# Graph attention by sorted prefix sums, then adjacency propagation, with pre-norms

A Trainium2 kernel in Tile, and a series of changes to it. Each change is traced through the code, then its result is given.

Each of the 32 batches is cut into steps that `at` places on a time line with `T = 80.0` between batches, so several batches overlap. The list is sorted by time and called under `tc.manual_schedule()`, which gives every engine its instructions in that order. Layer 0 ranks the 1024 query scores, scatters value rows to DRAM in rank order, and forms prefix and suffix sums with triangular matmuls over nine blocks; a gather then picks one row of sums per node. Layer 1 reloads `x`, adds the attention result, normalizes again and multiplies by the squared adjacency before storing. Rotating SBUF, PSUM and DRAM slots join the steps, and a tile takes its slot at its first write.

## The reference

~~~python
import numpy as np
import jax
import jax.numpy as jnp
def _softmax(x, axis=-1):
    return jax.nn.softmax(x, axis=axis)
def _gelu(x):
    return jax.nn.gelu(x, approximate=True)
def _silu(x):
    return jax.nn.silu(x)
def _sigmoid(x):
    return jax.nn.sigmoid(x)
def _layernorm(x, axis=-1, eps=1e-5):
    m = jnp.mean(x, axis=axis, keepdims=True)
    v = jnp.var(x, axis=axis, keepdims=True)
    return (x - m) / jnp.sqrt(v + eps)
def _scatter_add(tgt, idx, src, axis=0):
    return tgt.at[idx].add(src)
def _segment_sum(src, seg, n):
    return jax.ops.segment_sum(src, seg, n)
kernel_name = 'mk_adj_preln_d2_adj_1024_4aee23'
def setup_inputs(seed: int = 0):
    np.random.seed(seed)
    _w = jnp.asarray
    def _rec_inputs():
        import jax
        import jax.numpy as jnp
        _gk = jax.random.key(seed)
        x = -0.0003929 + 0.9999 * jax.random.normal(jax.random.fold_in(_gk, 1), (32, 512, 1024), jnp.float32)
        _a = jax.random.bernoulli(jax.random.fold_in(_gk, 2), 0.015625, (512, 512))
        _a = jnp.logical_or(_a, jnp.swapaxes(_a, -1, -2))
        _a = jnp.logical_or(_a, jnp.eye(512, dtype=bool))
        _af = _a.astype(jnp.float32)
        _af = _af * jax.random.uniform(jax.random.fold_in(_gk, 3), (512, 512), jnp.float32, 0.05, 0.198159)
        adj = _af
        return x, adj
    x, adj = _rec_inputs()
    def _L0_gnn_setup():
        import jax, jax.numpy as jnp
        import numpy as np
        NEG_SLOPE = 0.01
        key = jax.random.key(seed)
        k1, k2, k3, k4, k5 = jax.random.split(key, 5)
        B, C, N, O = (32, 512, 1024, 512)
        x = jax.random.normal(k1, (B, C, N), dtype=jnp.float32)
        wq = jax.random.normal(k2, (C,), dtype=jnp.float32) * (1.0 / np.sqrt(C))
        wk = jax.random.normal(k3, (C,), dtype=jnp.float32) * (1.0 / np.sqrt(C))
        wm = jax.random.normal(k4, (O, C), dtype=jnp.float32) * (1.0 / np.sqrt(C))
        bm = jax.random.normal(k5, (O,), dtype=jnp.float32) * 0.01
        return {'x': x, 'wq': wq, 'wk': wk, 'wm': wm, 'bm': bm}
    _L0_gnn_all = _L0_gnn_setup()
    _L0_gnn_in = {k: v for k, v in _L0_gnn_all.items() if k in ('wq', 'wk', 'bm', )}
    del _L0_gnn_all
    def _L1_gnn_setup():
        import jax, jax.numpy as jnp
        import numpy as np
        DIM = 199
        K_HOP = 3
        def _khop_support(n, k):
            A = np.eye(n, dtype=np.float64)
            idx = np.arange(n)
            A[idx, (idx + 1) % n] = 1.0
            A[(idx + 1) % n, idx] = 1.0
            S = np.linalg.matrix_power(A, k)
            return (S > 0).astype(np.float32)
        key = jax.random.key(seed)
        kx, kk = jax.random.split(key)
        batch, n, f = (256, DIM, 1024)
        x = jax.random.normal(kx, (batch, n, f), dtype=jnp.float32)
        support = jnp.asarray(_khop_support(n, K_HOP))
        limit = float(np.sqrt(6.0 / (n + n)))
        kernel = jax.random.uniform(kk, (n, n), minval=-limit, maxval=limit, dtype=jnp.float32)
        bias = jnp.zeros((f,), dtype=jnp.float32)
        return {'x': x, 'support': support, 'kernel': kernel, 'bias': bias}
    _L1_gnn_all = _L1_gnn_setup()
    _L1_gnn_in = {k: v for k, v in _L1_gnn_all.items() if k in ('bias', )}
    del _L1_gnn_all
    return {
        "x": x,
        "adj": adj,
        "L0_gnn_wq": _L0_gnn_in["wq"],
        "L0_gnn_wk": _L0_gnn_in["wk"],
        "L0_gnn_bm": _L0_gnn_in["bm"],
        "L1_gnn_bias": _L1_gnn_in["bias"],
    }
def reference(x, adj, L0_gnn_wq, L0_gnn_wk, L0_gnn_bm, L1_gnn_bias):
    import jax
    import jax.numpy as jnp
    def _L0_gnn_ref(x, wq, wk, wm, bm):
        import jax, jax.numpy as jnp
        import numpy as np
        NEG_SLOPE = 0.01
        q = jnp.einsum('c,bcn->bn', wq, x)
        k = jnp.einsum('c,bcn->bn', wk, x)
        scores = q[:, None, :] + k[:, :, None]
        scores = jnp.where(scores > 0, scores, NEG_SLOPE * scores)
        att = jax.nn.softmax(scores, axis=-1)
        agg = jnp.einsum('bcn,bmn->bcm', x, att)
        out = jnp.einsum('oc,bcm->bom', wm, agg) + bm[None, :, None]
        return jax.nn.relu(out)
    def _L1_gnn_ref(x, support, kernel, bias):
        import jax, jax.numpy as jnp
        import numpy as np
        DIM = 199
        K_HOP = 3
        def _khop_support(n, k):
            A = np.eye(n, dtype=np.float64)
            idx = np.arange(n)
            A[idx, (idx + 1) % n] = 1.0
            A[(idx + 1) % n, idx] = 1.0
            S = np.linalg.matrix_power(A, k)
            return (S > 0).astype(np.float32)
        W = support * kernel
        out = jnp.einsum('bnf,nm->bmf', x, W)
        out = out + bias
        return out
    h = jnp.maximum(_layernorm(x, axis=-1), 0.0)
    x = x + _L0_gnn_ref(h, L0_gnn_wq, L0_gnn_wk, adj, L0_gnn_bm)
    h = jnp.maximum(_layernorm(x, axis=-1), 0.0)
    x = x + _L1_gnn_ref(h, adj, adj, L1_gnn_bias)
    return x
~~~

## The kernel

This version passes the check below.

~~~python
from contextlib import ExitStack
import concourse.bass as bass
import concourse.tile as tile
from concourse import mybir
from concourse.bass import ts
from concourse.masks import make_identity, make_lower_triangular, make_upper_triangular
from concourse._compat import with_exitstack
F32 = mybir.dt.float32
BF16 = mybir.dt.bfloat16
U32 = mybir.dt.uint32
AF = mybir.ActivationFunctionType
ALU = mybir.AluOpType
AX = mybir.AxisListType
P = 128
HALF = 512
SLOPE = 0.01
EPS = 1e-5
DATA = 126
SPLIT = 31
QUAD = 32
ROUND = 12582912.0
FAR = -1.0e30
ORDER = (4, 3, 5, 2, 6, 1, 7, 0, 8)
@with_exitstack
def kernel_body(
    ctx: ExitStack,
    tc: tile.TileContext,
    x: bass.AP,
    adj: bass.AP,
    wq: bass.AP,
    wk: bass.AP,
    bm: bass.AP,
    bias: bass.AP,
    out: bass.AP,
):
    nc = tc.nc
    B, C, N = x.shape
    NC = C // P
    NN = N // P
    NH = N // HALF
    NB = N // DATA + 1
    NQ = N * QUAD // P
    W = C + 1
    const = ctx.enter_context(tc.tile_pool(name="const", bufs=1))
    xp = ctx.enter_context(tc.tile_pool(name="xp", bufs=5))
    yp = ctx.enter_context(tc.tile_pool(name="yp", bufs=7))
    hp = ctx.enter_context(tc.tile_pool(name="hp", bufs=NC))
    vp = ctx.enter_context(tc.tile_pool(name="vp", bufs=5))
    vsp = ctx.enter_context(tc.tile_pool(name="vsp", bufs=5))
    tp = ctx.enter_context(tc.tile_pool(name="tp", bufs=4))
    gp = ctx.enter_context(tc.tile_pool(name="gp", bufs=2))
    wp = ctx.enter_context(tc.tile_pool(name="wp", bufs=1))
    sp = ctx.enter_context(tc.tile_pool(name="sp", bufs=2))
    dr = ctx.enter_context(tc.tile_pool(name="dr", bufs=1, space=bass.MemoryType.DRAM))
    ps = ctx.enter_context(tc.tile_pool(name="ps", bufs=2, space=bass.MemoryType.PSUM))
    ps_s = ctx.enter_context(tc.tile_pool(name="ps_s", bufs=1, space=bass.MemoryType.PSUM))
    adjn = gp.tile([P, NC, C], F32, tag="G", name="adjn")
    nc.sync.dma_start(adjn, adj.rearrange("(r p) c -> p r c", p=P))
    wqk = const.tile([P, NC, QUAD], F32, name="wqk")
    nc.vector.memset(wqk, 0.0)
    nc.scalar.dma_start(wqk[:, :, 0], wq.rearrange("(c p) -> p c", p=P))
    nc.scalar.dma_start(wqk[:, :, 1], wk.rearrange("(c p) -> p c", p=P))
    bm_sb = const.tile([P, NC], F32, name="bm_sb")
    nc.scalar.dma_start(bm_sb, bm.rearrange("(c p) -> p c", p=P))
    bias_sb = const.tile([P, N], F32, name="bias_sb")
    nc.scalar.dma_start(bias_sb, bias.partition_broadcast(P))
    ident = const.tile([P, P], F32, name="ident")
    make_identity(nc, ident)
    before = const.tile([P, P], F32, name="before")
    make_lower_triangular(nc, before, diag=False)
    mask_b = const.tile([P, P], F32, name="mask_b")
    make_upper_triangular(nc, mask_b, diag=False)
    nc.vector.memset(mask_b[:, 0:1], 1.0)
    mask_a = const.tile([P, P], F32, name="mask_a")
    make_lower_triangular(nc, mask_a, diag=True)
    nc.vector.memset(mask_a[:, 32:33], 1.0)
    ones = const.tile([P, P], F32, name="ones")
    nc.vector.memset(ones, 1.0)
    eps_sb = const.tile([P, 1], F32, name="eps_sb")
    nc.vector.memset(eps_sb, EPS)
    nbm = const.tile([P, NC], F32, name="nbm")
    nc.vector.tensor_scalar(nbm, bm_sb, -1.0, None, ALU.mult)
    vds = [dr.tile([NB * P, W], F32, name=f"vd_{i}") for i in range(2)]
    tds = [dr.tile([NB * P, 2 * W], F32, name=f"td_{i}") for i in range(2)]
    qds = [dr.tile([P // QUAD, NQ], F32, name=f"qd_{i}") for i in range(2)]
    pad = vp.tile([P, W], F32, tag="v", name="pad")
    nc.vector.memset(pad, 0.0)
    nc.vector.memset(pad[:, C : C + 1], FAR)
    for i in range(2):
        for h in range(NB):
            nc.sync.dma_start(vds[i][ts(h, P), :], pad)
    wmT = const.tile([P, NC, C], F32, name="wmT")
    for c in range(NC):
        pt = ps.tile([P, HALF], F32, tag="mm", name=f"pt_{c}")
        for o in range(NC):
            nc.tensor.transpose(pt[:, ts(o, P)], adjn[:, o, ts(c, P)], ident)
        nc.vector.tensor_copy(wmT[:, c, :], pt)
    wsq = const.tile([P, NC, C], F32, name="wsq")
    nc.gpsimd.tensor_tensor(wsq, adjn, adjn, ALU.mult)
    steps = []
    def at(t, f, *args):
        steps.append((t, len(steps), f, args))
    class Batch:
        pass
    def load(s, c):
        t = xp.tile([P, N], F32, tag="x", name=f"x_{s.b}_{c}")
        nc.sync.dma_start(t, x[s.b, ts(c, P), :])
        s.x[c] = t
    def reload(s, c):
        t = yp.tile([P, N], F32, tag="y", name=f"y_{s.b}_{c}")
        nc.sync.dma_start(t, x[s.b, ts(c, P), :])
        s.x[c] = t
    def shift(s, c):
        nc.gpsimd.tensor_scalar(s.x[c], s.x[c], bm_sb[:, c : c + 1], 1.0, ALU.add, ALU.mult)
    def stats(s, layer, c):
        if c == 0:
            s.mv = sp.tile([P, NC, 2], F32, tag=f"mv{layer}", name=f"mv{layer}_{s.b}")
        st = sp.tile([P, NH, 6], F32, tag=f"st{layer}", name=f"st{layer}_{s.b}_{c}")
        for i in range(NH):
            nc.vector.bn_stats(st[:, i, :], s.x[c][:, ts(i, HALF)])
        nc.vector.bn_aggr(s.mv[:, c, :], st.rearrange("p i s -> p (i s)"))
    def norm(s, layer):
        std = sp.tile([P, NC], F32, tag=f"std{layer}", name=f"std{layer}_{s.b}")
        nc.scalar.activation(std, s.mv[:, :, 1], AF.Sqrt, bias=eps_sb)
        s.rstd = sp.tile([P, NC], F32, tag=f"rstd{layer}", name=f"rstd{layer}_{s.b}")
        nc.vector.reciprocal(s.rstd, std)
        s.nmr = sp.tile([P, NC], F32, tag=f"nmr{layer}", name=f"nmr{layer}_{s.b}")
        nc.vector.scalar_tensor_tensor(s.nmr, s.mv[:, :, 0], -1.0, s.rstd, ALU.mult, ALU.mult)
        s.h = []
    def relu(s, layer, c):
        h = hp.tile(
            [P, N], F32, tag=f"h{layer}", name=f"h{layer}_{s.b}_{c}", bufs=NC + 1 - layer
        )
        nc.scalar.activation(
            h, s.x[c], AF.Relu, bias=s.nmr[:, c : c + 1], scale=s.rstd[:, c : c + 1]
        )
        s.h.append(h)
        if layer == 1:
            nc.gpsimd.tensor_tensor(s.x[c], s.x[c], bias_sb, ALU.add)
    def scores(s):
        pq = ps_s.tile([P, NQ], F32, tag="small", name=f"pq_{s.b}")
        for c in range(NC):
            for g in range(P // QUAD):
                nc.tensor.matmul(
                    pq[ts(g, QUAD), :], wqk[:, c, :], s.h[c][:, ts(g, NQ)],
                    start=(c == 0), stop=(c == NC - 1),
                )
        s.qr = sp.tile([P, NQ], F32, tag="qr", name=f"qr_{s.b}", bufs=1)
        nc.vector.tensor_copy(s.qr, pq)
        qd = qds[s.b % 2]
        nc.sync.dma_start(qd, s.qr[0:P:QUAD, :])
        s.qrow = wp.tile([P, N], F32, tag="qrow", name=f"qrow_{s.b}")
        nc.sync.dma_start(s.qrow, qd.rearrange("g n -> (g n)").partition_broadcast(P))
    def columns(s):
        pr = ps_s.tile([P, NQ // P, P], F32, tag="small", name=f"pr_{s.b}")
        for i in range(NQ // P):
            nc.tensor.transpose(pr[:, i, :], s.qr[:, ts(i, P)], ident)
        s.qk = sp.tile([P, 2, NN], F32, tag="qk", name=f"qk_{s.b}")
        for t in range(2):
            nc.vector.tensor_copy(
                s.qk[:, t, :].rearrange("p (g i) -> p g i", i=NQ // P),
                pr.rearrange("p i (g r) -> p g i r", r=QUAD)[:, :, :, t],
            )
    def factors(s):
        qmax = sp.tile([P, 1], F32, tag="qmax", name=f"qmax_{s.b}")
        nc.vector.tensor_reduce(qmax, s.qrow, AX.X, ALU.max)
        s.nq = sp.tile([P, 2], F32, tag="nq", name=f"nq_{s.b}")
        nc.vector.tensor_scalar(s.nq[:, 0:1], qmax, -1.0, None, ALU.mult)
        nc.vector.tensor_scalar(s.nq[:, 1:2], qmax, -SLOPE, None, ALU.mult)
        top = sp.tile([P, NN], F32, tag="top", name=f"top_{s.b}")
        nc.vector.tensor_scalar(top, s.qk[:, 1, :], qmax, 0.0, ALU.add, ALU.max)
        s.B = sp.tile([P, NN], F32, tag="B", name=f"B_{s.b}", bufs=4)
        nc.scalar.activation(s.B, top, AF.Exp, scale=SLOPE - 1.0)
        s.cnt = sp.tile([P, 3, NN], F32, tag="cnt", name=f"cnt_{s.b}")
        s.sgn = sp.tile([P, NN], F32, tag="sgn", name=f"sgn_{s.b}")
    def rank(s, j):
        qc = s.qk[:, 0, j : j + 1]
        junk = wp.tile([P, N], BF16, tag="junk", name=f"junk_{s.b}_{j}")
        first = 0.0
        if j:
            nc.vector.tensor_scalar(
                junk[:, 0 : j * P], s.qrow[:, 0 : j * P], qc, None, ALU.is_le, ALU.add,
                accum_out=s.cnt[:, 0, j : j + 1],
            )
            first = s.cnt[:, 0, j : j + 1]
        nc.vector.tensor_scalar(
            junk[:, j * P :], s.qrow[:, j * P :], qc, first, ALU.is_lt, ALU.add,
            accum_out=s.cnt[:, 1, j : j + 1],
        )
        nc.vector.scalar_tensor_tensor(
            junk[:, ts(j, P)], s.qrow[:, ts(j, P)], qc, before, ALU.is_equal, ALU.mult,
            accum_out=s.cnt[:, 2, j : j + 1],
        )
    def low(s, j):
        junk = wp.tile([P, N], BF16, tag="junk2", name=f"junk2_{s.b}_{j}")
        nc.scalar.activation(
            junk, s.qrow, AF.Sign, bias=s.qk[:, 1, j : j + 1], accum_out=s.sgn[:, j : j + 1]
        )
    def rows_of(rk, name, b):
        t = sp.tile([P, NN], F32, tag="it", name=f"it{name}_{b}")
        nc.vector.tensor_scalar(
            t, rk, 1.0 / DATA, 0.5 / DATA - 0.5, ALU.mult, ALU.add
        )
        nc.vector.tensor_scalar(t, t, ROUND, -ROUND, ALU.add, ALU.add)
        g = sp.tile([P, NN], F32, tag="ig", name=f"ig{name}_{b}")
        nc.vector.scalar_tensor_tensor(g, t, -float(DATA), rk, ALU.mult, ALU.add)
        nc.vector.tensor_scalar(g, g, SPLIT - 0.5, 1.0, ALU.is_gt, ALU.add)
        nc.vector.scalar_tensor_tensor(t, t, 2.0, rk, ALU.mult, ALU.add)
        idx = sp.tile([P, NN], U32, tag=f"idx{name}", name=f"idx{name}_{b}", bufs=3)
        nc.vector.tensor_tensor(idx, t, g, ALU.add)
        return idx
    def to_rows(s):
        rk = sp.tile([P, NN], F32, tag="rk", name=f"rk_{s.b}")
        nc.vector.tensor_tensor(rk, s.cnt[:, 1, :], s.cnt[:, 2, :], ALU.add)
        s.idx = rows_of(rk, "q", s.b)
    def from_rows(s):
        rk = sp.tile([P, NN], F32, tag="rk2", name=f"rk2_{s.b}")
        nc.vector.tensor_scalar(rk, s.sgn, -0.5, N / 2.0, ALU.mult, ALU.add)
        nc.vector.tensor_scalar(rk, rk, ROUND, -ROUND, ALU.add, ALU.add)
        s.idg = rows_of(rk, "r", s.b)
    def value(s, j):
        pv = ps.tile([P, HALF], F32, tag="mm", name=f"pv_{s.b}_{j}")
        for c in range(NC):
            nc.tensor.matmul(
                pv, s.h[c][:, ts(j, P)], wmT[:, c, :], start=(c == 0), stop=(c == NC - 1)
            )
        s.pv[j] = pv
    def spread(s, j):
        v = vp.tile([P, W], F32, tag="v", name=f"v_{s.b}_{j}")
        nc.gpsimd.tensor_copy(v[:, C:W], s.qk[:, 0, j : j + 1])
        nc.scalar.copy(v[:, 0:C], s.pv.pop(j))
        s.v[j] = v
    def scatter(s, j):
        nc.gpsimd.indirect_dma_start(
            vds[s.b % 2][:, :], bass.IndirectOffsetOnAxis(ap=s.idx[:, j : j + 1], axis=0),
            s.v.pop(j)[:, :], None,
        )
    def fetch(s):
        for i in range(0, NB, 3):
            t = vsp.tile([P, 3, W], F32, tag="vs", name=f"vs_{s.b}_{i}")
            for n in range(3):
                h = ORDER[i + n]
                s.vs[h] = t[:, n, :]
                nc.sync.dma_start(t[:, n, :], vds[s.b % 2][ts(h, P), :])
            s.vq.append(t[:, :, C])
    def weights(s):
        s.w = sp.tile([P, 2, NB], F32, tag="w", name=f"w_{s.b}")
        q = sp.tile([P, NB], F32, tag="q", name=f"q_{s.b}")
        for i, t in enumerate(s.vq):
            for n in range(3):
                h = ORDER[3 * i + n]
                nc.vector.tensor_copy(q[:, h : h + 1], t[:, n : n + 1])
        nc.scalar.activation(s.w[:, 0, :], q, AF.Exp, bias=s.nq[:, 0:1])
        nc.scalar.activation(s.w[:, 1, :], q, AF.Exp, bias=s.nq[:, 1:2], scale=SLOPE)
        e = sp.tile([P, 2, NB], F32, tag="e", name=f"e_{s.b}")
        nc.vector.memset(e, 0.0)
        for h in range(NB - 2, -1, -1):
            nc.vector.tensor_tensor(
                e[:, 0, h : h + 1], e[:, 0, h + 1 : h + 2], s.w[:, 0, h + 1 : h + 2], ALU.add
            )
        for h in range(1, NB):
            nc.vector.tensor_tensor(
                e[:, 1, h : h + 1], e[:, 1, h - 1 : h], s.w[:, 1, h - 1 : h], ALU.add
            )
        pd = ps_s.tile([P, 2, NB], F32, tag="small", name=f"pd_{s.b}")
        for k, mask in enumerate((mask_a, mask_b)):
            nc.tensor.matmul(pd[:, k, :], mask, s.w[:, k, :], start=True, stop=False)
            nc.tensor.matmul(pd[:, k, :], ones, e[:, k, :], start=False, stop=True)
        s.den = sp.tile([P, 2, NB], F32, tag="den", name=f"den_{s.b}")
        nc.vector.tensor_copy(s.den, pd)
        nc.gpsimd.memset(s.vs[NB - 1][32:33, 0:C], 0.0)
        nc.gpsimd.memset(s.vs[0][0:1, 0:C], 0.0)
    def stationary(s, i):
        s.sm[i] = []
        for k, (mask, h, row) in enumerate(((mask_a, NB - 1 - i, 32), (mask_b, i, 0))):
            m = sp.tile([P, P], F32, tag="sm", name=f"sm_{s.b}_{i}_{k}", bufs=6)
            nc.vector.tensor_scalar(
                m, mask, s.w[:, k, h : h + 1], ident[:, row : row + 1], ALU.mult, ALU.add
            )
            s.sm[i].append(m)
    def scan(s, i):
        s.pt[i] = []
        for k, h in enumerate((NB - 1 - i, i)):
            p = ps.tile([P, C], F32, tag="sc", name=f"sc_{s.b}_{i}_{k}", bufs=3)
            nc.tensor.matmul(p, s.sm[i][k], s.vs[h][:, 0:C], start=True, stop=True)
            s.pt[i].append(p)
        s.sm.pop(i)
    def sums(s, i):
        for k, h in enumerate((NB - 1 - i, i)):
            t = tp.tile([P, W], F32, tag="t", name=f"t_{s.b}_{i}_{k}")
            nc.scalar.copy(t[:, 0:C], s.pt[i][k])
            if i < NB - 1:
                row, to = (32, h - 1) if k == 0 else (0, h + 1)
                nc.gpsimd.tensor_copy(s.vs[to][row : row + 1, 0:C], t[row : row + 1, 0:C])
            nc.gpsimd.tensor_copy(t[:, C:W], s.den[:, k, h : h + 1])
            nc.sync.dma_start(tds[s.b % 2][ts(h, P), k * W : (k + 1) * W], t)
        s.pt.pop(i)
    def gather(s, j):
        if j % 4 == 0:
            s.g[j // 4] = gp.tile([P, 4, 2 * W], F32, tag="G", name=f"g_{s.b}_{j // 4}")
        nc.gpsimd.indirect_dma_start(
            s.g[j // 4][:, j % 4, :], None,
            tds[s.b % 2][:, :], bass.IndirectOffsetOnAxis(ap=s.idg[:, j : j + 1], axis=0),
        )
    def share(s, i):
        g = s.g[i]
        bb = s.B[:, 4 * i : 4 * i + 4]
        den = sp.tile([P, 4], F32, tag="dn", name=f"dn_{s.b}_{i}")
        nc.vector.tensor_tensor(den, g[:, :, 2 * W - 1], bb, ALU.mult)
        nc.vector.tensor_tensor(den, den, g[:, :, W - 1], ALU.add)
        rd = sp.tile([P, 2, 4], F32, tag="rd", name=f"rd_{s.b}_{i}")
        nc.vector.reciprocal(rd[:, 0, :], den)
        nc.vector.tensor_tensor(rd[:, 1, :], rd[:, 0, :], bb, ALU.mult)
        s.r[i] = []
        for j in range(4):
            r = g[:, j, 0:C]
            nc.scalar.mul(r, g[:, j, 0:C], rd[:, 0, j : j + 1])
            nc.vector.scalar_tensor_tensor(
                r, g[:, j, W : W + C], rd[:, 1, j : j + 1], r, ALU.mult, ALU.add
            )
            s.r[i].append(r)
    def turn(s, i, o):
        pt = ps.tile([P, HALF], F32, tag="tr", name=f"tr_{s.b}_{i}_{o}")
        for j in range(4):
            nc.tensor.transpose(pt[:, ts(j, P)], s.r[i][j][:, ts(o, P)], ident)
        xh = s.x[o][:, ts(i, HALF)]
        nc.vector.scalar_tensor_tensor(xh, pt, nbm[:, o : o + 1], xh, ALU.max, ALU.add)
    def propagate(s, c, i):
        pg = ps.tile([P, HALF], F32, tag="mm", name=f"pg_{s.b}_{c}_{i}")
        for r in range(NC):
            nc.tensor.matmul(
                pg, wsq[:, r, ts(c, P)], s.h[r][:, ts(i, HALF)],
                start=(r == 0), stop=(r == NC - 1),
            )
        s.pg[c, i] = pg
    def finish(s, c, i):
        xh = s.x[c][:, ts(i, HALF)]
        nc.vector.tensor_tensor(xh, xh, s.pg.pop((c, i)), ALU.add)
        if i == NH - 1:
            nc.sync.dma_start(out[s.b, ts(c, P), :], s.x[c])
    T = 80.0
    for b in range(B):
        s = Batch()
        s.b, s.pv, s.v, s.sm, s.pt, s.g, s.r, s.pg = b, {}, {}, {}, {}, {}, {}, {}
        s.x, s.vs, s.vq = {}, {}, []
        t0 = b * T
        for c in range(NC):
            at(t0 - 44 + 2.6 * c, load, s, c)
            at(t0 - 24 + 3.2 * c, stats, s, 0, c)
            at(t0 + 38 + 2.6 * c, relu, s, 0, c)
        at(t0 - 10, norm, s, 0)
        at(t0 + 51, scores, s)
        at(t0 + 54, columns, s)
        at(t0 + 70, factors, s)
        for j in range(NN):
            at(t0 + 72 + 4 * j, rank, s, j)
            at(t0 + 72 + 4 * j, low, s, j)
            at(t0 + 86 + 4.4 * j, value, s, j)
            at(t0 + 90.5 + 4.4 * j, spread, s, j)
            at(t0 + 108 + max(1.6 * j, 4.4 * j - 15), scatter, s, j)
        at(t0 + 104, to_rows, s)
        at(t0 + 106, from_rows, s)
        at(t0 + 183, fetch, s)
        at(t0 + 208, weights, s)
        for i in range(NB):
            at(t0 + 211 + 7.6 * i, stationary, s, i)
            at(t0 + 218 + 7.6 * i, scan, s, i)
            at(t0 + 220 + 7.6 * i, sums, s, i)
        for j in range(NN):
            at(t0 + 296 + 1.5 * j, gather, s, j)
        for c in range(NC):
            at(t0 + 290 + 4 * c, reload, s, c)
            at(t0 + 307 + 3 * c, shift, s, c)
        for i in range(2):
            at(t0 + 320 + 9 * i, share, s, i)
            for o in range(NC):
                at(t0 + 326 + 9 * i + 1.5 * o, turn, s, i, o)
        for c in range(NC):
            at(t0 + 336 + 3 * c, stats, s, 1, c)
            at(t0 + 350 + 2.6 * c, relu, s, 1, c)
        at(t0 + 348, norm, s, 1)
        for c in range(NC):
            for i in range(NH):
                u = 2 * c + i
                at(t0 + 362 + 4.4 * u, propagate, s, c, i)
                at(t0 + 366 + 4.4 * u, finish, s, c, i)
    steps.sort(key=lambda e: e[:2])
    with tc.manual_schedule():
        for _, _, f, args in steps:
            f(*args)
_INS = ["x", "adj", "L0_gnn_wq", "L0_gnn_wk", "L0_gnn_bm", "L1_gnn_bias"]
def kernel(**inputs):
    import numpy as _np
    import concourse.bacc as _bacc
    import concourse.tile as _tile
    from concourse import mybir as _mybir
    from concourse.bass_utils import run_bass_kernel_spmd as _run
    nc = _bacc.Bacc("TRN2", target_bir_lowering=False, num_devices=1)
    arrays, args = {}, []
    for name in _INS:
        a = _np.ascontiguousarray(inputs[name])
        arrays[f"in_{name}_dram"] = a
        args.append(
            nc.dram_tensor(f"in_{name}_dram", a.shape, _mybir.dt.from_np(a.dtype), kind="ExternalInput").ap()
        )
    shape = inputs["x"].shape
    args.append(nc.dram_tensor("out_0_dram", shape, _mybir.dt.float32, kind="ExternalOutput").ap())
    with _tile.TileContext(nc) as tc:
        kernel_body(tc, *args)
    r = _run(nc, [arrays], core_ids=[0])
    return r.results[0]["out_0_dram"]
~~~

## The check

Each version is built for the chip and then run in the instruction-level simulator with its race detector on. The run must end, and the outputs must be finite and agree with the reference within bounds. A version can fail by a data race (a PSUM bank conflict among them), a semaphore race, a deadlock, NaN or inf, wrong values, a read of memory that it has not written, or a refusal by the build. The simulator fills memory that was never written with NaN and refuses most reads of bytes that still belong to an earlier tile. Tile gives a tile its slot at its first write; tiles of one tag take their slots in the order in which the code first writes them, while other ready work may be reordered; a deadlock over slots is found when the kernel is built.

## Change 1, to the kernel above

~~~diff
--- before.py
+++ after.py
@@ -102,10 +102,12 @@
         steps.append((t, len(steps), f, args))
     class Batch:
         pass
-    def load(s, c):
-        t = xp.tile([P, N], F32, tag="x", name=f"x_{s.b}_{c}")
-        nc.sync.dma_start(t, x[s.b, ts(c, P), :])
-        s.x[c] = t
+    def load(s):
+        s.x = []
+        for c in range(NC):
+            t = xp.tile([P, N], F32, tag="x", name=f"x_{s.b}_{c}")
+            nc.sync.dma_start(t, x[s.b, ts(c, P), :])
+            s.x.append(t)
     def reload(s, c):
         t = yp.tile([P, N], F32, tag="y", name=f"y_{s.b}_{c}")
         nc.sync.dma_start(t, x[s.b, ts(c, P), :])
@@ -342,48 +344,48 @@
     for b in range(B):
         s = Batch()
         s.b, s.pv, s.v, s.sm, s.pt, s.g, s.r, s.pg = b, {}, {}, {}, {}, {}, {}, {}
-        s.x, s.vs, s.vq = {}, {}, []
+        s.vs, s.vq = {}, []
         t0 = b * T
-        for c in range(NC):
-            at(t0 - 44 + 2.6 * c, load, s, c)
-            at(t0 - 24 + 3.2 * c, stats, s, 0, c)
-            at(t0 + 38 + 2.6 * c, relu, s, 0, c)
-        at(t0 - 10, norm, s, 0)
-        at(t0 + 51, scores, s)
-        at(t0 + 54, columns, s)
-        at(t0 + 70, factors, s)
+        at(t0 - 18, load, s)
+        for c in range(NC):
+            at(t0 + 0 + 3 * c, stats, s, 0, c)
+            at(t0 + 32 + 2.6 * c, relu, s, 0, c)
+        at(t0 + 16, norm, s, 0)
+        at(t0 + 45, scores, s)
+        at(t0 + 48, columns, s)
+        at(t0 + 66, factors, s)
         for j in range(NN):
-            at(t0 + 72 + 4 * j, rank, s, j)
-            at(t0 + 72 + 4 * j, low, s, j)
-            at(t0 + 86 + 4.4 * j, value, s, j)
-            at(t0 + 90.5 + 4.4 * j, spread, s, j)
-            at(t0 + 108 + max(1.6 * j, 4.4 * j - 15), scatter, s, j)
-        at(t0 + 104, to_rows, s)
-        at(t0 + 106, from_rows, s)
-        at(t0 + 183, fetch, s)
-        at(t0 + 208, weights, s)
+            at(t0 + 67 + 3.2 * j, rank, s, j)
+            at(t0 + 67 + 3.2 * j, low, s, j)
+            at(t0 + 80 + 4.4 * j, value, s, j)
+            at(t0 + 84.5 + 4.4 * j, spread, s, j)
+            at(t0 + 96 + max(1.5 * j, 4.4 * j - 9), scatter, s, j)
+        at(t0 + 93, to_rows, s)
+        at(t0 + 95, from_rows, s)
+        at(t0 + 125, fetch, s)
+        at(t0 + 150, weights, s)
         for i in range(NB):
-            at(t0 + 211 + 7.6 * i, stationary, s, i)
-            at(t0 + 218 + 7.6 * i, scan, s, i)
-            at(t0 + 220 + 7.6 * i, sums, s, i)
+            at(t0 + 153 + 8.2 * i, stationary, s, i)
+            at(t0 + 160 + 8.2 * i, scan, s, i)
+            at(t0 + 162 + 8.2 * i, sums, s, i)
         for j in range(NN):
-            at(t0 + 296 + 1.5 * j, gather, s, j)
-        for c in range(NC):
-            at(t0 + 290 + 4 * c, reload, s, c)
-            at(t0 + 307 + 3 * c, shift, s, c)
+            at(t0 + 240 + 1.5 * j, gather, s, j)
+        for c in range(NC):
+            at(t0 + 232 + 4 * c, reload, s, c)
+            at(t0 + 250 + 3 * c, shift, s, c)
         for i in range(2):
-            at(t0 + 320 + 9 * i, share, s, i)
+            at(t0 + 260 + 9 * i, share, s, i)
             for o in range(NC):
-                at(t0 + 326 + 9 * i + 1.5 * o, turn, s, i, o)
-        for c in range(NC):
-            at(t0 + 336 + 3 * c, stats, s, 1, c)
-            at(t0 + 350 + 2.6 * c, relu, s, 1, c)
-        at(t0 + 348, norm, s, 1)
+                at(t0 + 265 + 9 * i + 1.5 * o, turn, s, i, o)
+        for c in range(NC):
+            at(t0 + 276 + 3 * c, stats, s, 1, c)
+            at(t0 + 290 + 2.6 * c, relu, s, 1, c)
+        at(t0 + 288, norm, s, 1)
         for c in range(NC):
             for i in range(NH):
                 u = 2 * c + i
-                at(t0 + 362 + 4.4 * u, propagate, s, c, i)
-                at(t0 + 366 + 4.4 * u, finish, s, c, i)
+                at(t0 + 302 + 4.4 * u, propagate, s, c, i)
+                at(t0 + 306 + 4.4 * u, finish, s, c, i)
     steps.sort(key=lambda e: e[:2])
     with tc.manual_schedule():
         for _, _, f, args in steps:
~~~

The change turns `load` into one step that fetches all four `x` tiles and moves most steps of a batch to new times, mostly earlier. Two things are to be checked: whether the two `mm` slots always come free when `value`/`spread` of one batch interleave with `propagate`/`finish` of another, and whether the five `vs` slots cover `fetch` while the previous batch's `scan` and `sums` still use theirs.

Times here count from one batch's `t0`. `value` j stands at 80 + 4.4j and its reader `spread` at 84.5 + 4.4j; the batch three earlier has `propagate` u at 62 + 4.4u and `finish` at 66 + 4.4u. From 83.6 the list has `finish` 4, `propagate` 5 at 84.0, `value` 1 at 84.4. There `value` 0 and `propagate` 5 fill both `mm` slots and TensorE waits. The next entries, at 84.5, are a `gather` whose stores stand at 67.6, and `spread` 0, whose `nc.scalar.copy` reads matmuls from 80. The release needs only earlier entries. `value` 2 (88.8) and 3 (93.2) are followed directly by their releasing `spread` at 88.9 and 93.3, and `finish` 7 at 96.8 ends the overlap.

`fetch` writes three `vs` tiles, holding blocks 4,3,5, then 2,6,1, then 7,0,8. `scan` i reads blocks 8−i and i, so the first tile is last read by `scan` 5 at 201. The next batch's `fetch` stands at 205: two old tiles plus three new ones make five, which the five slots hold.

Verdict: it passes the check.

Result: the version passed the check.

## Change 2, on top of change 1

~~~diff
--- before.py
+++ after.py
@@ -171,7 +171,7 @@
         nc.vector.tensor_scalar(s.nq[:, 1:2], qmax, -SLOPE, None, ALU.mult)
         top = sp.tile([P, NN], F32, tag="top", name=f"top_{s.b}")
         nc.vector.tensor_scalar(top, s.qk[:, 1, :], qmax, 0.0, ALU.add, ALU.max)
-        s.B = sp.tile([P, NN], F32, tag="B", name=f"B_{s.b}", bufs=4)
+        s.B = sp.tile([P, NN], F32, tag="B", name=f"B_{s.b}")
         nc.scalar.activation(s.B, top, AF.Exp, scale=SLOPE - 1.0)
         s.cnt = sp.tile([P, 3, NN], F32, tag="cnt", name=f"cnt_{s.b}")
         s.sgn = sp.tile([P, NN], F32, tag="sgn", name=f"sgn_{s.b}")
~~~

The change drops `bufs=4` from the `B` tile in `factors`, so the tag takes the two slots of pool `sp`. Two things are to be checked: whether both `share` steps of a batch can finish reading `s.B` before `factors` two batches later must write its slot, and whether the `sums` copies feeding `gather` can proceed while that `nc.scalar.activation` waits.

`factors` stands at `t0 + 66`, and `share`, which reads `bb` from `s.B`, at `t0 + 260` and `t0 + 269`. On the common time line `factors` of batches 0, 1 and 2 falls at 66, 146 and 226; `share` of batch 0 falls at 260 and 269, of batch 1 at 340 and 349. At 226 the tiles of batches 0 and 1 hold both slots, so batch 2's write waits for readers placed later in the list.

That write is a ScalarE activation, and the Trainium skill, "PSUM — Partial Sum Buffer", states that ScalarE's queue is strict FIFO. `sums` i stands at 162 + 8.2i: for batch 0, i = 7 is ahead at 219.4, but i = 8 is behind at 227.6. Its `nc.scalar.copy(t[:, 0:C], s.pt[i][k])` cannot start, so its stores to blocks 0 and 8 of `tds` never issue.

`gather` of batch 0 reads `tds[s.b % 2][:, :]`, every block, and waits for those stores. `share` needs `g` before it can read `bb`. Batch 0's slot therefore waits on copies queued behind the very activation that waits for the slot.

Verdict: it deadlocks.

Result: the version deadlocked.

~~~text
DeadlockException: Deadlock detected!
Tile B_2_953 (needed by I-954, InstActivation from kernel.py::175) is waiting for a slot of tag 'B' of pool 'sp' (bufs=2); all of that tag's slots are held by B_0_265, B_1_513.
If the tiles on a line above must be live at the same time, raise bufs= for their tag or give some of them another tag.
  line 410, in kernel: with _tile.TileContext(nc) as tc:
~~~

## Change 3, to the kernel above

~~~diff
--- before.py
+++ after.py
@@ -169,7 +169,7 @@
         nc.vector.tensor_scalar(s.nq[:, 1:2], qmax, -SLOPE, None, ALU.mult)
         top = sp.tile([P, NN], F32, tag="top", name=f"top_{s.b}")
         nc.vector.tensor_scalar(top, s.qk[:, 1, :], qmax, 0.0, ALU.add, ALU.max)
-        s.B = sp.tile([P, NN], F32, tag="B", name=f"B_{s.b}", bufs=4)
+        s.B = sp.tile([P, NN], F32, tag="B", name=f"B_{s.b}")
         nc.scalar.activation(s.B, top, AF.Exp, scale=SLOPE - 1.0)
         s.cnt = sp.tile([P, 3, NN], F32, tag="cnt", name=f"cnt_{s.b}")
         s.sgn = sp.tile([P, NN], F32, tag="sgn", name=f"sgn_{s.b}")
@@ -206,7 +206,7 @@
         nc.vector.scalar_tensor_tensor(g, t, -float(DATA), rk, ALU.mult, ALU.add)
         nc.vector.tensor_scalar(g, g, SPLIT - 0.5, 1.0, ALU.is_gt, ALU.add)
         nc.vector.scalar_tensor_tensor(t, t, 2.0, rk, ALU.mult, ALU.add)
-        idx = sp.tile([P, NN], U32, tag=f"idx{name}", name=f"idx{name}_{b}", bufs=3)
+        idx = sp.tile([P, NN], U32, tag=f"idx{name}", name=f"idx{name}_{b}")
         nc.vector.tensor_tensor(idx, t, g, ALU.add)
         return idx
     def to_rows(s):
~~~

The change removes `bufs=4` from `B` and `bufs=3` from the `idx` tiles, leaving each tag the two slots of `sp`. Two things are to be checked: whether `s.B` is released by `share` without depending on work behind the `factors` write two batches later, and whether `idxr` is released by `gather` without depending on vector work behind the corresponding `from_rows` write.

`factors` stands at `t0 + 70` and `share` at `t0 + 320` and `t0 + 329`. For batch 2 the `B` write falls at 230, while batch 0's `share` falls at 320 and 329 and batch 1's at 400 and 409, so both slots are held. ScalarE takes its instructions in list order, and batch 0's `sums` i stands at 220 + 7.6i: i = 2 at 235.2 through i = 8 at 280.8 are behind the waiting activation. Without their `nc.scalar.copy` the `tds` stores do not issue, `gather` at 296 lacks its input, and `share` lacks `g`. The slot's release waits for the waiter.

`idxr` holds a second circle. Batch 2's `from_rows` writes it on VectorE at 266, while batch 0's `gather` reads its slot from 296. That `gather` needs `scan` 8, which needs `stationary` 8 on VectorE at 271.8, behind the write. `idxq` is clear: batch 0's last `scatter` is at 123.8, `to_rows` of batch 2 at 264.

The `B` circle is met first: 230 precedes 266, and `from_rows` needs `low` results queued on ScalarE after that activation.

Verdict: it deadlocks.

Result: the version deadlocked.

~~~text
DeadlockException: Deadlock detected!
Tile B_2_846 (needed by I-847, InstActivation from kernel.py::173) is waiting for a slot of tag 'B' of pool 'sp' (bufs=2); all of that tag's slots are held by B_0_282, B_1_518.
If the tiles on a line above must be live at the same time, raise bufs= for their tag or give some of them another tag.
  line 408, in kernel: with _tile.TileContext(nc) as tc:
~~~

## Change 4, on top of change 1

~~~diff
--- before.py
+++ after.py
@@ -371,8 +371,7 @@
         for j in range(NN):
             at(t0 + 240 + 1.5 * j, gather, s, j)
         for c in range(NC):
-            at(t0 + 232 + 4 * c, reload, s, c)
-            at(t0 + 250 + 3 * c, shift, s, c)
+            at(t0 + 246 + 2 * c, shift, s, c)
         for i in range(2):
             at(t0 + 260 + 9 * i, share, s, i)
             for o in range(NC):
~~~

The change removes the `reload` steps and retimes `shift`, so the second half of a batch works on the `x` tiles that `load` brought in. Two things are to be checked: whether `s.x[c]` still holds unmodified `x` when `shift` runs, and whether the five `xp` slots let the next batch's `load` proceed without its `value` tiles in `mm` and this batch's `propagate` waiting on each other.

In layer 0, `stats` only reads `s.x[c]`, and `relu` reads it and writes `h`; the in-place add of `bias_sb` sits under `if layer == 1:`. So `shift` at `t0 + 246 + 2 * c` finds `x` unmodified.

Without `yp`, an `x` tile lives until `finish` stores it: batch 0's first at 310.4. `load` of batch 1 stands at 62. Four of the five slots are batch 0's; batch 1's c = 0 takes the fifth and c = 1 waits. The Trainium skill's "Trainium Architecture — The Big Picture" gives each engine one instruction stream, so on `nc.sync` batch 0's `fetch` at 125 and its output store at 310.4 stay behind that load. The store is what would release the slot.

The stall spreads. `stats` of batch 1, c = 1, at 83 holds VectorE; `norm` at 96 then holds ScalarE; batch 0's `spread` 3 at 97.7 cannot read its tile. `value` 3 and 4 keep both `mm` slots, and `value` 5 at 102 stops TensorE long before `propagate` at 302. Every way to a free `x` slot is closed.

Verdict: it deadlocks.

Result: the version deadlocked.

~~~text
DeadlockException: Deadlock detected!
Tile x_1_1_252 (needed by I-253, InstDMACopy from kernel.py::109) is waiting for a slot of tag 'x' of pool 'xp' (bufs=5); all of that tag's slots are held by x_0_0_183, x_0_1_185, x_0_2_187, x_0_3_189, x_1_0_250.
Tile pv_0_5_411 (needed by I-412, InstMatmult from kernel.py::226) is waiting for a slot of tag 'mm' of pool 'ps' (bufs=2); all of that tag's slots are held by pv_0_3_365, pv_0_4_397.
If the tiles on a line above must be live at the same time, raise bufs= for their tag or give some of them another tag.
  line 409, in kernel: with _tile.TileContext(nc) as tc:
~~~

## Change 5, on top of change 1

~~~diff
--- before.py
+++ after.py
@@ -108,10 +108,12 @@
             t = xp.tile([P, N], F32, tag="x", name=f"x_{s.b}_{c}")
             nc.sync.dma_start(t, x[s.b, ts(c, P), :])
             s.x.append(t)
-    def reload(s, c):
-        t = yp.tile([P, N], F32, tag="y", name=f"y_{s.b}_{c}")
-        nc.sync.dma_start(t, x[s.b, ts(c, P), :])
-        s.x[c] = t
+    def reload(s):
+        s.x = []
+        for c in range(NC):
+            t = yp.tile([P, N], F32, tag="y", name=f"y_{s.b}_{c}")
+            nc.sync.dma_start(t, x[s.b, ts(c, P), :])
+            s.x.append(t)
     def shift(s, c):
         nc.gpsimd.tensor_scalar(s.x[c], s.x[c], bm_sb[:, c : c + 1], 1.0, ALU.add, ALU.mult)
     def stats(s, layer, c):
@@ -368,11 +370,11 @@
             at(t0 + 153 + 8.2 * i, stationary, s, i)
             at(t0 + 160 + 8.2 * i, scan, s, i)
             at(t0 + 162 + 8.2 * i, sums, s, i)
+        at(t0 + 230, reload, s)
         for j in range(NN):
             at(t0 + 240 + 1.5 * j, gather, s, j)
         for c in range(NC):
-            at(t0 + 232 + 4 * c, reload, s, c)
-            at(t0 + 250 + 3 * c, shift, s, c)
+            at(t0 + 246 + 2 * c, shift, s, c)
         for i in range(2):
             at(t0 + 260 + 9 * i, share, s, i)
             for o in range(NC):
~~~

The change makes `reload` one step that fetches all four `y` tiles at `t0 + 230`, and retimes `shift`. Two things are to be checked: whether the fourth `y` tile gets one of the seven `yp` slots without blocking the previous batch's output DMA in `finish`, on `nc.sync` too, and whether rebinding `s.x` comes after every layer-0 use and before every `shift` and `turn`.

`reload` now writes four `y` tiles at `t0 + 230`; a `y` tile is last read by the output DMA in `finish` with i = 1, at 306 + 4.4(2c + 1). For batch 0 that is 310.4 for c = 0, then 319.2, 328 and 336.8. Batch 1's `reload` falls at 310, when all four tiles of batch 0 are still live. Its c = 0, 1, 2 take the three remaining slots; c = 3 is the eighth tile for seven slots.

The fourth load and the output DMA are both issued by `nc.sync`, and the Trainium skill, "Trainium Architecture — The Big Picture", gives each engine a single instruction stream. The load at 310 stands ahead of the store at 310.4. The load waits for batch 0's c = 0 slot; that slot waits for the store to read it; the store waits behind the load. The three new tiles cannot release either, since their own stores begin at 390.4.

The rebinding is in order: the last layer-0 use is `relu` at `t0 + 39.8`, `shift` follows at 246 and `turn` at 265. The slot circle alone stops the kernel.

Verdict: it deadlocks.

Result: the version deadlocked.

~~~text
DeadlockException: Deadlock detected!
Tile y_1_3_1584 (needed by I-1585, InstDMACopy from kernel.py::115) is waiting for a slot of tag 'y' of pool 'yp' (bufs=7); all of that tag's slots are held by y_0_0_970, y_0_1_972, y_0_2_974, y_0_3_976, y_1_0_1578, y_1_1_1580, y_1_2_1582.
Tile pv_3_5_1906 (needed by I-1907, InstMatmult from kernel.py::228) is waiting for a slot of tag 'mm' of pool 'ps' (bufs=2); all of that tag's slots are held by pv_3_3_1826, pv_3_4_1868.
If the tiles on a line above must be live at the same time, raise bufs= for their tag or give some of them another tag.
  line 412, in kernel: with _tile.TileContext(nc) as tc:
~~~

## Change 6, on top of change 1

~~~diff
--- before.py
+++ after.py
@@ -208,7 +208,7 @@
         nc.vector.scalar_tensor_tensor(g, t, -float(DATA), rk, ALU.mult, ALU.add)
         nc.vector.tensor_scalar(g, g, SPLIT - 0.5, 1.0, ALU.is_gt, ALU.add)
         nc.vector.scalar_tensor_tensor(t, t, 2.0, rk, ALU.mult, ALU.add)
-        idx = sp.tile([P, NN], U32, tag=f"idx{name}", name=f"idx{name}_{b}", bufs=3)
+        idx = sp.tile([P, NN], U32, tag=f"idx{name}", name=f"idx{name}_{b}")
         nc.vector.tensor_tensor(idx, t, g, ALU.add)
         return idx
     def to_rows(s):
~~~

The change removes `bufs=3` from the `idx` tile in `rows_of`, so `idxq` and `idxr` each take the two slots of pool `sp`. Two things are to be checked: whether every `gather` of a batch has read `s.idg` before `from_rows` two batches later writes that `idxr` slot, and whether every `scatter` has read `s.idx` before `to_rows` reuses its `idxq` slot.

`from_rows` writes `idxr` at `t0 + 95`, and `gather` j reads a column of `s.idg` at `t0 + 240 + 1.5 * j`, the last at 250.5. Batch 0's tile therefore spans 95 to 250.5 and batch 1's 175 to 330.5. Batch 2 first writes its tile at 160 + 95 = 255, after all eight gathers of batch 0 in the list. Those gathers need the `tds` stores of `sums`, whose last step is at 227.6, the index tile itself, and `G` slots, which in later batches the previous batch's last `turn` frees at 198.5 counted from the same `t0`; all of these precede 255. The VectorE write may wait for the gathers to complete, yet everything they need is already ahead of it on every queue. Two slots hold the two live tiles.

`to_rows` writes `idxq` at `t0 + 93`. `scatter` j stands at 96 + max(1.5j, 4.4j − 9), so j = 7 is at 117.8, after the last `spread` at 115.3 that supplies its `v` tile. The next `to_rows` falls at 173 and the one reusing the slot at 253. One `idxq` tile is live at a time, so its two slots cover it.

Verdict: it passes the check.

Result: the version passed the check.
